# A change to a kernel

A Trainium2 kernel in raw Bass. Each change is traced through the code before it is run; then its result is given, and at the end why.

## The inputs

From the reference program:

~~~python
kernel_name = 'mk_conv_attn_hybrid_d2_conv_nchw128_r2_04ec46'
~~~

The reference program's inputs, by name, type and shape:

~~~text
x: float32 [8, 64, 32, 32]
L0_conv_offset_w: float32 [18, 64, 3, 3]
L0_conv_offset_b: float32 [18]
L0_conv_weight: float32 [64, 64, 3, 3]
L0_conv_bias: float32 [64]
L1_attn_w_q: float32 [1024, 64]
L1_attn_w_k: float32 [1024, 64]
L1_attn_w_v: float32 [1024, 64]
L1_attn_w_o: float32 [64, 1024]
L1_ffn_sigma: float32 [16]
L1_ffn_phi: float32 [2048, 16]
L1_ffn_M_u: float32 [4, 3, 64, 64]
L1_ffn_M_phi_plus: float32 [4, 16, 64, 64]
L1_ffn_M_phi_minus: float32 [4, 16, 64, 64]
L1_ffn_log_weights: float32 [4]
L1_ffn_gumbel: float32 [4]
~~~

## The kernel

This version passes the check below. Parts that the changes do not touch are left out, as marked.

~~~python
from contextlib import ExitStack
import numpy as np
import concourse.bass as bass
from concourse import mybir
F32 = mybir.dt.float32
BF16 = mybir.dt.bfloat16
F32R = mybir.dt.float32r
I32 = mybir.dt.int32
ALU = mybir.AluOpType
ACT = mybir.ActivationFunctionType
AX = mybir.AxisListType
P = 128
B, C, H, W = 8, 64, 32, 32
S = H * W
G = B // 2
NT = S // P
# ... lines 17 to 19 left out
NCH = -(-PIX // P)
# ... lines 21 to 25 left out
HB = 512
MASKED = -1.0e30
# ... lines 28 to 37 left out
def wait_apart(eng, sem, value, apart):
    eng.wait_ge(sem, value)
    eng.sem_inc(apart, 1)
def open_memory(nc, ctx, stage):
    def sb(name, shape, dt=F32):
        return ctx.enter_context(nc.sbuf_tensor(f"{stage}_{name}", shape, dt))
# ... lines 44 to 48 left out
def offsets_stage(nc, m, d):
    with ExitStack() as ctx:
        sb, ps, sem = open_memory(nc, ctx, "offsets")
# ... lines 52 to 64 left out
        offS = sb("offS", [36, S])
# ... lines 66 to 78 left out
        s_const = sem("const")
        s_w = sem("w")
        s_zero = sem("zero")
        s_dve = sem("dve")
        s_apart = sem("apart")
# ... lines 84 to 97 left out
        with nc.Block() as block:
            @block.vector
            def _(dve):
                dve.memset(xpad[:, :, :], 0.0).then_inc(s_zero, 1)
                dve.memset(offw[:, :, :], 0.0).then_inc(s_zero, 1)
                dve.memset(zrow[:, :], 0.0).then_inc(s_zero, 1)
# ... lines 104 to 108 left out
        with nc.Block() as block:
            @block.sync
            def _(sp):
                for g in range(G):
                    sp.dma_start(m.X[:, g, :], d.x[2 * g:2 * g + 2].rearrange("b c h w -> (b c) (h w)")).then_inc(s_x, 16)
                sp.dma_start(pair_avg[:, :], d.pair_avg).then_inc(s_const, 16)
# ... lines 115 to 117 left out
                sp.dma_start(base[:, :, :, :], d.base).then_inc(s_const, 16)
                sp.dma_start(rowbase[:, :], d.rowbase).then_inc(s_const, 16)
                sp.dma_start(m.ident[:, :], d.ident).then_inc(s_const, 16)
                sp.wait_ge(s_zero, 3)
                for corner in range(4):
                    shift = HP * (corner // 2) + corner % 2
                    for n, first in ((FRONT - shift, 0), (shift, FRONT - shift + B * PIX)):
                        if n:
                            sp.dma_start(d.table[first:first + n, corner, :], zrow[0:n, :]).then_inc(s_ends, 16)
# ... lines 127 to 142 left out
                sp.wait_ge(s_const, 64)
            @block.vector
            def _(dve):
                do = Chain(dve, s_dve)
                dve.wait_ge(s_x, 16 * G)
                for g in range(G):
                    for h in range(2):
                        ins = dve.bn_stats(stats[:, g, h, :], m.X[:, g, h * HB:(h + 1) * HB])
# ... lines 151 to 160 left out
                do(dve.tensor_tensor(var[:, :], mv[:, :, 1], dev[:, :], ALU.add))
                dve.sem_inc(s_sq, 1)
                dve.wait_ge(s_avg, 2)
                do(dve.tensor_scalar(var[:, :], psA[:, G:2 * G], GN_EPS, None, ALU.add))
# ... lines 165 to 167 left out
                dve.wait_ge(s_const, 64)
                N = 11
                with dve.Fori(0, G) as g:
                    step = Chain(dve, s_dve, g * N + do.n)
                    dve.wait_ge(s_pixps, 3 * g + 3)
                    dve.tensor_scalar(xpad[:, 1:H + 1, 1:W + 1], m.X[:, g, :].rearrange("p (h w) -> p h w", h=H),
# ... lines 174 to 176 left out
                    step(dve.tensor_tensor(at[:, :, :, :, :].rearrange("p t b k y -> p (t b k y)"),
                                           psT[:, 0:NT * 36],
                                           base[:, :, :, :].rearrange("p t b o -> p (t b o)"), ALU.add))
# ... lines 180 to 189 left out
                    step(dve.tensor_scalar(near_, far_, -1.0, 1.0, ALU.mult, ALU.add))
# ... lines 191 to 197 left out
                    step(dve.scalar_tensor_tensor(
                        out=idxf[:, g, :, :, :].rearrange("p t b k -> p (t b k)"),
                        in0=fl[:, :, :, :, 0].rearrange("p t b k -> p (t b k)"), scalar=float(HP),
                        in1=fl[:, :, :, :, 1].rearrange("p t b k -> p (t b k)"), op0=ALU.mult, op1=ALU.add))
# ... lines 202 to 204 left out
                do(dve.tensor_tensor(flat, flat, rowbase[:, :], ALU.add))
                do(dve.tensor_copy(m.IDX[:, :, :, :].rearrange("p n b k -> p (n b k)"), flat))
            @block.tensor
            def _(pe):
                pe.wait_ge(s_const, 64)
# ... lines 210 to 214 left out
                with pe.Fori(0, G) as g:
# ... lines 216 to 234 left out
                    wait_apart(pe, s_offread, g + 1, s_apart)
# ... lines 236 to 239 left out
            def _(act):
# ... lines 241 to 243 left out
                with act.Fori(0, G) as g:
# ... lines 245 to 248 left out
                    for k, w, n in ((0, 4, P), (1, 4, P), (2, 1, P), (2, 1, PIX - (NCH - 1) * P)):
# ... lines 250 to 253 left out
                        first = 4 * k if n == P else NCH - 1
                        ins = act.activation(pixT[0:n, first:first + w, :].rearrange("p a b -> p (a b)"),
                                             psP[0:n, k, (first % 4) * P:(first % 4 + w) * P], ACT.Copy)
                        if k < 2 or n < P:
                            ins.then_inc(s_pixT, 1)
def deform_stage(nc, m, d):
    with ExitStack() as ctx:
        sb, ps, sem = open_memory(nc, ctx, "deform")
# ... lines 262 to 296 left out
        s_apart = sem("apart")
# ... lines 298 to 315 left out
        with nc.Block() as block:
# ... lines 317 to 335 left out
            def _(pool):
                with pool.Fori(0, G * NT) as it:
                    for r in range(2):
                        wait_apart(pool, s_gfree[r], it + 1, s_apart)
                        pool.tensor_copy(idx[:, r, :], m.IDX[:, it, r, :]).then_inc(s_idx, 1)
                        wait_apart(pool, s_idx, 2 * it + r + 1, s_apart)
# ... lines 342 to 347 left out
            def _(dve):
# ... lines 349 to 353 left out
                with dve.Fori(0, G) as g:
                    with dve.Fori(0, NT) as t:
                        for r in range(2):
# ... lines 357 to 362 left out
                            step(dve.tensor_tensor(half[:, :, :, :].rearrange("p k q c -> p k (q c)"),
                                                   gat[:, r, :, 0:2, :].rearrange("p k q c -> p k (q c)"),
                                                   gat[:, r, :, 2:4, :].rearrange("p k q c -> p k (q c)"), ALU.add))
                            dve.sem_inc(s_gfree[r], 1)
                            dve.wait_ge(s_smpT, 2 * it + r + 1)
                            dve.tensor_tensor(smp[:, r, :].rearrange("p (k c) -> p k c", k=K2), half[:, :, 0, :],
                                              half[:, :, 1, :], ALU.add).then_inc(s_smp, 1)
# ... lines 370 to 375 left out
                        dve.sem_inc(s_apart, 1)
# ... lines 377 to 379 left out
                        step(dve.tensor_scalar(var[:, :], mv[:, :, 1], LN_EPS, None, ALU.add))
# ... lines 381 to 391 left out
            def _(pe):
                pe.wait_ge(s_w, 48)
                with pe.Fori(0, G * NT) as it:
# ... lines 395 to 411 left out
                    wait_apart(pe, s_xn, it + 1, s_apart)
# ... lines 413 to 416 left out
            def _(act):
                with act.Fori(0, G) as g:
                    with act.Fori(0, NT) as t:
                        it = g * NT + t
                        act.wait_ge(s_res, 2 * it + 2)
                        act.activation(xs[:, :], m.X[:, g, bass.ds(t * P, P)], ACT.Copy).then_inc(s_xs, 1)
# ... lines 423 to 431 left out
                            act.activation(m.T[:, g * 2 + (r + 1), t, :], psR[:, r, 0:C], ACT.Copy).then_inc(s_out, 1)
                        act.wait_ge(s_var, it + 1)
                        act.activation(std[:, :], var[:, :], ACT.Sqrt).then_inc(s_std, 1)
                        act.wait_ge(s_xnT, it + 1)
                        act.wait_ge(s_st, 16 * it + 16)
                        act.activation(xT[0:C, :, :], psX[0:C, :, :], ACT.Copy).then_inc(s_xh, 1)
STEPS = [(0,), (3,), (1,), (2,), (4, 5), (7, 6)]
NS = len(STEPS)
UNITS = {
    0: [[("rope", 0), ("max", 7)], [("max", 6), ("rope", 1)], [("rope", 2), ("max", 5, 1)], [("max", 4, 0), ("rope", 3)],
        [("max", 3, 2), ("v", 0)], [("row",), ("out",), ("v", 1)]],
    1: [[("max", 7)], [("max", 6)], [("max", 5)], [("max", 4, 0), ("max", 2)], [("max", 3, 1)], [("row",), ("out",)]],
}
LAST_MAX = [[u for units in UNITS[h] for u in units if u[0] == "max"][-1] for h in range(2)]
FIRST_MAX = [[u for units in UNITS[h] for u in units if u[0] == "max"][0] for h in range(2)]
BODY_HEADS = 4
UPPER_AT = {1: 0, 2: 1, 3: 2, 4: 3}
SLOTS = 3
PV_LAG = 2
PV_AT = {(0, "end"): -2, (1, "before"): -1, (2, "end"): 0, (3, "end"): 1, (4, "end"): 2, (5, "end"): 3}
LEAVE_AT = 1
ORDER = [(h, j, u) for h in range(BODY_HEADS) for j in range(NS) for u in [("S", j)] + UNITS[h % 2][j]]
AHEAD = [(2, NS - 1, ("rope", r)) for r in range(4)] + [(2, NS - 1, ("v", 0)), (2, NS - 1, ("v", 1))] + \
        [(3, NS - 1, u) for units in UNITS[1] for u in units if u[0] in ("max", "row")]
N_BODY, N_AHEAD = len(ORDER), len(AHEAD)
assert N_BODY % SLOTS == 0
BY_ACT = ("S", "row")
def reads_before(units, n, by_act):
    return sum((u[0] in BY_ACT) == by_act for _, _, u in units[:n])
ACT_AHEAD, DVE_AHEAD = reads_before(AHEAD, N_AHEAD, True), reads_before(AHEAD, N_AHEAD, False)
ACT_BODY, DVE_BODY = reads_before(ORDER, N_BODY, True), reads_before(ORDER, N_BODY, False)
def columns(step):
    tiles = STEPS[step]
    if len(tiles) == 1:
        width = S - P * tiles[0]
        lead = HB - width // 2 if width > HB else 0
        return lead, [(tiles[0], P * tiles[0], lead, lead + width)]
    if tiles[0] > tiles[1]:
        return P, [(tiles[0], S - 2 * P, 0, 2 * P), (tiles[1], P * tiles[1], 2 * P, 2 * P + S - P * tiles[1])]
    first = S - P * tiles[0]
    return 0, [(tiles[0], P * tiles[0], 0, first), (tiles[1], P * tiles[1], first, first + S - P * tiles[1])]
def by_bank(first, end):
    return [(max(first, c), min(end, c + HB)) for c in range(0, S, HB) if max(first, c) < min(end, c + HB)]
def widths(step):
    return sum(S - P * j for j in STEPS[step])
def places(kind):
    return [i for i, (_, _, u) in enumerate(ORDER) if u[0] == kind]
def attention_stage(nc, m, d):
    NIT = B * HEADS // BODY_HEADS
    CB = HEADS // BODY_HEADS
    poff, pstep, ptot = {}, [], 0
    for tiles in STEPS:
        if tiles[0] % 4 == 3:
            ptot += P
        pstep.append(ptot)
        for j in tiles:
            poff[j] = ptot
            ptot += S - P * j
    with ExitStack() as ctx:
        sb, ps, sem = open_memory(nc, ctx, "attention")
        xb = sb("xb", [P, 2, S], F32R)
        wt = sb("wt", [P, 2, 2, 5, P], F32R)
        wo = sb("wo", [E + 1, HEADS, E + 1])
        cosT = sb("cosT", [P, S])
        sinT = sb("sinT", [P, S])
        KA = sb("KA", [P, 4, S], F32R)
        QA = sb("QA", [P, 4, S], F32R)
        KB = sb("KB", [P, 4, S], F32R)
        QB = sb("QB", [P, 4, S], F32R)
        tA = sb("tA", [P, 2, HB])
        tB = sb("tB", [P, 2, HB])
        qk = sb("qk", [P, 2, HB])
        probs = sb("probs", [P, 2, S])
        probs_h = sb("probs_h", [P, ptot], F32R)
        probs_l = sb("probs_l", [P, ptot], F32R)
        Vh = sb("Vh", [P, 2, NT, 2, E + 1], F32R)
        Vl = sb("Vl", [P, 2, NT, 2, E], F32R)
        yT = sb("yT", [E + 1, 2, S])
        scaled = sb("scaled", [P, NT, C])
        mx = sb("mx", [P, 2, NT])
# ... lines 512 to 519 stand in the diff
        s_init = sem("init")
        s_zero = sem("zero")
        s_ones = sem("ones")
        s_apart = sem("apart")
        s_in = [sem("in0"), sem("in1")]
        s_full = sem("full")
        s_act = sem("act")
        s_dve = sem("dve")
        s_hi = sem("hi")
        s_pv = sem("pv")
        s_lo = sem("lo")
        s_sum = sem("sum")
        s_H = sem("H")
        s_dup = sem("dup")
        s_L = sem("L")
        s_low = sem("low")
        s_rec = sem("rec")
        s_mx = sem("mx")
        s_y = sem("y")
        with nc.Block() as block:
            @block.sync
            def _(sp):
                sp.wait_ge(s_init, 4)
                for h in range(2):
# ... lines 544 to 550 stand in the diff
                pool.memset(Vh[:, :, :, :, :].bitcast(F32), 1.0).then_inc(s_init, 1)
                pool.memset(Vl[:, :, :, :, :].bitcast(F32), 0.0).then_inc(s_init, 1)
                pool.memset(wo[:, :, :], 0.0).then_inc(s_init, 1)
                pool.wait_ge(s_init, 3)
                pool.memset(wo[E:E + 1, :, E:E + 1], 1.0).then_inc(s_init, 1)
                pool.wait_ge(s_init, 4)
                pool.memset(probs_l[:, :].bitcast(F32), 0.0).then_inc(s_ones, 1)
                pool.memset(probs_h[:, :].bitcast(F32), 1.0).then_inc(s_ones, 1)
                pool.wait_ge(s_ones, 2)
                for j in (3, 7):
                    pool.memset(probs_h[:, poff[j] - P:poff[j]].bitcast(F32), 0.0).then_inc(s_ones, 1)
            @block.vector
            def _(dve):
                for t in (QB, KB):
                    dve.memset(t[E:P, 0:4:2, :].bitcast(F32), 0.0)
                    dve.memset(t[0:E, 1:4:2, :].bitcast(F32), 0.0).then_inc(s_zero, 1)
                dve.wait_ge(s_zero, 2)
                dve.memset(KB[E:E + 2, 0:4:2, :].bitcast(F32), 1.0)
# ... lines 569 to 575 stand in the diff
        def v_columns(slot):
            return pss[:, slot, :].rearrange("p (t b a e) -> p t b a e", t=4, b=2, a=2)[:, :, 1, :, :]
        with nc.Block() as block:
            @block.sync
            def _(sp):
                def load(r, image, pair):
                    sp.dma_start(xb[:, r, :].bitcast(F32), d.xn[image]).then_inc(s_in[r], 16)
                    sp.dma_start(wt[:, r, :, :, :].rearrange("p s a n -> p (s a n)").bitcast(F32),
                                 d.wsplit[pair].rearrange("p s n -> p (s n)")).then_inc(s_in[r], 16)
                def copy(pp, w, done):
                    sp.wait_ge(s_H, done)
                    for n in range(2):
                        rows, others = slice(E * n, E * n + E), slice(E * (1 - n), E * (1 - n) + E)
                        src = (KA, QA)[w][rows, 2 * pp + n, :]
                        dst = KB[rows, 2 * pp + n, :] if w == 0 else QA[others, 2 * pp + n, :]
                        sp.dma_start(dst.bitcast(F32), src.bitcast(F32)).then_inc(s_dup, 16)
                load(0, 0, 0)
                load(1, 0, 1)
                for w in range(2):
                    copy(0, w, 2 * w + 4)
                sp.wait_ge(s_full, 6)
                load(0, 0, 2)
                v1, v0 = [i for i, (_, _, u) in enumerate(ORDER) if u == ("v", 1)]
                with sp.Fori(0, B) as b:
                    with sp.Fori(0, CB) as c:
                        it = b * CB + c
                        for pp, last_v in ((1, v1), (0, v0)):
                            for w in range(2):
                                copy(pp, w, 8 * it + (4 * (2 - pp) + 2 * w + 4))
                            sp.wait_ge(s_full, it * N_BODY + (N_AHEAD + last_v + 1))
                            cc = c + (2 - pp)
                            load(pp, (b + cc // CB) % B, (cc % CB) * 2 + pp)
                sp.wait_ge(s_in[0], 32 * NIT + 64)
                sp.wait_ge(s_in[1], 32 * NIT + 32)
                sp.wait_ge(s_dup, 64 * (2 * NIT + 1))
            @block.tensor
            def _(pe):
                def unit(h, u, slot, it, head=None):
                    kind = u[0]
                    out = pss[:, slot, :]
                    nh = (h + 1) % BODY_HEADS
                    pp = 1 - h // 2
                    if kind == "S":
                        j = u[1]
                        if j == 0:
                            pe.wait_ge(s_L, 4 * (2 * it + h // 2) + 4)
                            pe.wait_ge(s_act, it * ACT_BODY + (ACT_AHEAD + ROW_READ[h]))
                        for kt_, q0, c0, c1 in columns(j)[1]:
                            for a, (kt, qt) in enumerate(((KA, QA), (KB, QB))):
                                for p0, p1 in by_bank(c0, c1):
# ... lines 626 to 632 stand in the diff
                            pe.wait_ge(s_dup, 64 * (2 * it + (h + 1) // 2) + 64)
                            pe.wait_ge(s_L, 4 * (2 * it + (h + 1) // 2) + 2)
                        first = 0
                        for i in u[1:]:
# ... lines 637 to 647 stand in the diff
                            ins = pe.matmul(out[0:2, i * P:(i + 1) * P], mx_b[:, nh % 2, i, :], identb[:, :],
                                            start=True, stop=True)
                    elif kind == "rope":
                        w, c = divmod(u[1], 2)
                        if u[1] == 0:
                            pe.wait_ge(s_in[pp], 32 * (it + 1 + h // 2))
                        for a in range(2):
                            for part in range(2):
                                ins = pe.matmul(out[:, a * HB:(a + 1) * HB], wt[:, pp, part, 2 * (1 - w) + a, :],
                                                xb[:, pp, c * HB:(c + 1) * HB], start=(part == 0), stop=(part == 1))
                    elif kind == "v":
                        for t in range(4):
                            tok = (4 * u[1] + t) * P
                            for part in range(2):
                                ins = pe.matmul(out[:, 2 * t * P:2 * (t + 1) * P], xb[:, pp, tok:tok + P],
                                                wt[:, pp, part, 3:5, :].rearrange("p a n -> p (a n)"),
                                                start=(part == 0), stop=(part == 1))
                    elif kind == "out":
                        project(out, (h - 1) % 2, BODY_HEADS * it + h + 1, head)
                        return
                    ins.then_inc(s_full, 1)
                def project(out, buffer, count, head):
                    pe.wait_ge(s_y, count)
                    for t in range(NT):
                        ins = pe.matmul(out[:, t * P:t * P + E + 1], yT[:, buffer, t * P:(t + 1) * P], wo[:, head, :],
                                        start=True, stop=True)
                    ins.then_inc(s_full, 1)
                keys = [kt_ for tiles in STEPS for kt_ in tiles]
                last_key = [kt_ for kt_ in keys if kt_ < 4][-1], keys[-1]
                def pv(it, h, j):
                    pe.wait_ge(s_lo, BODY_HEADS * NS * it + NS * h + j + 3 + NS)
                    if j == 0 and (h >= 0):
                        pe.wait_ge(s_y, BODY_HEADS * it + h + 1)
                    for kt_ in STEPS[j]:
                        q = poff[kt_] - P * kt_
                        for a, (v, cols, pr) in enumerate(((Vh, E + 1, probs_h), (Vl, E, probs_h), (Vh, E + 1, probs_l))):
                            for c0, c1 in by_bank(P * kt_, S):
                                c0 = min(c0, c1 - 2 * P)
                                ins = pe.matmul(psY[0:cols, c0:c1], v[:, (h % BODY_HEADS) // 2, kt_, h % 2, :], pr[:, q + c0:q + c1],
                                                start=(a == 0 and j == 0),
                                                stop=(a == 2 and kt_ == last_key[c1 // HB - 1]),
                                                skip_group_check=True)
                    ins.then_inc(s_pv, 1)
                def pv_due(it, n, place):
                    h, j, _ = ORDER[n]
                    if (j, place) in PV_AT:
                        step = PV_AT[j, place]
                        pv(it, h - (step < 0), step % NS)
                for n, (h, _, u) in enumerate(AHEAD):
                    if n >= SLOTS:
                        by_act = AHEAD[n - SLOTS][2][0] in BY_ACT
                        pe.wait_ge(s_act if by_act else s_dve, reads_before(AHEAD, n - SLOTS, by_act) + 1)
                    unit(h, u, n % SLOTS, -1)
                    if u == ("v", 1):
                        for j in range(NS - PV_LAG):
                            pv(0, -1, j)
                with pe.Fori(0, B) as b:
                    with pe.Fori(0, CB) as c:
                        it = b * CB + c
                        for n, (h, j, u) in enumerate(ORDER):
                            pv_due(it, n, "before" if u[0] == "S" else None)
                            if n >= SLOTS:
                                by_act = ORDER[n - SLOTS][2][0] in BY_ACT
                                count = reads_before(ORDER, n - SLOTS, by_act) + 1
                                pe.wait_ge(s_act if by_act else s_dve,
                                           it * (ACT_BODY if by_act else DVE_BODY) + ((ACT_AHEAD if by_act else DVE_AHEAD) + count))
                            elif n == 0:
                                pe.wait_ge(s_act, it * ACT_BODY + ACT_AHEAD)
                                pe.wait_ge(s_dve, it * DVE_BODY + DVE_AHEAD)
                            unit(h, u, (N_AHEAD + n) % SLOTS, it, (BODY_HEADS * c + HEADS - 1) % HEADS if h == 0 else BODY_HEADS * c + (h - 1))
                            pv_due(it, n, "after" if u[0] == "S" else None)
                            pv_due(it, n, "end" if n + 1 == N_BODY or ORDER[n + 1][2][0] == "S" else None)
                for j in range(NS - PV_LAG, NS):
                    pv(NIT, -1, j)
                pe.wait_ge(s_act, NIT * ACT_BODY + ACT_AHEAD)
                pe.wait_ge(s_dve, NIT * DVE_BODY + DVE_AHEAD)
                project(pss[:, 0, :], 1, BODY_HEADS * NIT + 1, HEADS - 1)
            @block.scalar
            def _(act):
                def leave(it, h):
                    act.wait_ge(s_pv, BODY_HEADS * NS * it + NS * h + 2 * NS)
                    act.activation(yT[:, h % 2, :], psY[0:E + 1, :], ACT.Copy).then_inc(s_y, 1)
                def unit(h, u, slot, n, it):
                    nh = (h + 1) % BODY_HEADS
                    pp = 1 - h // 2
                    if u[0] == "S":
                        j = u[1]
                        width = widths(j)
                        lead, _ = columns(j)
                        act.wait_ge(s_full, n + 1)
                        act.wait_ge(s_lo, BODY_HEADS * NS * it + NS * h + j + 1 + NS)
                        act.activation(probs[:, j % 2, 0:width], pss[:, slot, lead:lead + width], ACT.Exp,
                                       scale=float(E) ** -0.5)
                        act.wait_ge(s_pv, BODY_HEADS * NS * it + NS * h + j + 1)
                        act.activation(probs_h[:, pstep[j]:pstep[j] + width], pss[:, slot, lead:lead + width], ACT.Exp,
                                       scale=float(E) ** -0.5).then_inc(s_act, 1)
                    if u[0] == "row":
                        row = 0 if nh % 2 else E
                        act.wait_ge(s_full, n + 1)
                        act.activation(QB[row:row + 2, nh, :], pss[0:2, slot, :], ACT.Copy, scale=-1.0).then_inc(s_act, 1)
                    if u[0] == "v":
                        act.wait_ge(s_full, n + 1)
                        act.activation(Vh[:, pp, 4 * u[1]:4 * u[1] + 4, :, 0:E],
                                       v_columns(slot), ACT.Copy).then_inc(s_hi, 1)
                def upper(r, R, pp):
                    w, c = divmod(r, 2)
                    dst, cols = (KA, QA)[w], slice(c * HB, (c + 1) * HB)
                    act.wait_ge(s_sum, R + r + 3)
                    act.activation(dst[0:E, 2 * pp, cols], qk[0:E, r % 2, :], ACT.Copy)
                    act.activation(dst[E:P, 2 * pp + 1, cols], qk[E:P, r % 2, :], ACT.Copy).then_inc(s_H, 1)
                for n, (h, _, u) in enumerate(AHEAD):
                    if n in (4, 5):
                        for r in (2 * (n - 4), 2 * (n - 4) + 1):
                            upper(r, 0, 0)
                    unit(h, u, n % SLOTS, n, -1)
                with act.Fori(0, NIT) as it:
                    for n, (h, j, u) in enumerate(ORDER):
                        unit(h, u, (N_AHEAD + n) % SLOTS, it * N_BODY + (N_AHEAD + n), it)
                        if u[0] == "S" and j == LEAVE_AT:
                            leave(it, h - 1)
                        if (n + 1 == N_BODY or ORDER[n + 1][2][0] == "S") and h % 2 == 0 and j in UPPER_AT:
                            upper(UPPER_AT[j], 8 * it + (4 if h == 0 else 8), 1 - h // 2)
                leave(NIT, -1)
            @block.vector
            def _(dve):
                def add_out(slot, image, before):
                    out = pss[:, slot, :].rearrange("p (t c) -> p t c", t=NT)
                    dve.reciprocal(rec[:, :], out[:, :, E]).then_inc(s_rec, 1)
                    dve.wait_ge(s_rec, 2 * before + 1)
                    dve.tensor_tensor(scaled[:, :, :], out[:, :, 0:E], rec[:, :].unsqueeze(2).to_broadcast([P, NT, E]),
                                      ALU.mult).then_inc(s_rec, 1)
                    dve.wait_ge(s_rec, 2 * before + 2)
                    dve.sem_inc(s_dve, 1)
                    t = m.T[:, image, :, :].rearrange("p t c -> p (t c)")
                    dve.tensor_tensor(t, t, scaled[:, :, :].rearrange("p t c -> p (t c)"), ALU.add)
                def unit(h, u, slot, n, R, hi, image=None, before=None):
                    nh = (h + 1) % BODY_HEADS
                    pp = 1 - h // 2
                    if u[0] not in BY_ACT:
                        dve.wait_ge(s_full, n + 1)
# ... lines 788 to 795 stand in the diff
                        r = u[1]
                        cols = slice((r % 2) * HB, (r % 2 + 1) * HB)
                        dve.wait_ge(s_sum, R + r + 1)
                        dve.tensor_tensor(tA[:, r % 2, :], pss[:, slot, 0:HB], cosT[:, cols], ALU.mult)
                        dve.tensor_tensor(tB[:, r % 2, :], pss[:, slot, HB:2 * HB], sinT[:, cols],
                                          ALU.mult).then_inc(s_dve, 1)
                    if u[0] == "v":
                        tiles = slice(4 * u[1], 4 * u[1] + 4)
                        dve.wait_ge(s_hi, hi)
                        dve.tensor_tensor(Vl[:, pp, tiles, :, :],
                                          v_columns(slot),
                                          Vh[:, pp, tiles, :, 0:E].bitcast(F32), ALU.subtract).then_inc(s_dve, 1)
                    if u[0] == "out":
                        add_out(slot, image, before)
                def split_maxima(h, seen, before):
                    nh = (h + 1) % BODY_HEADS
                    dve.wait_ge(s_dve, seen)
                    dve.tensor_copy(mx_b[:, nh % 2, :, 0], mx[:, nh % 2, :]).then_inc(s_mx, 1)
                    dve.wait_ge(s_mx, before + 1)
                    dve.tensor_tensor(mx_b[:, nh % 2, :, 1], mx[:, nh % 2, :], mx_b[:, nh % 2, :, 0],
                                      ALU.subtract).then_inc(s_mx, 1)
                for n, (h, _, u) in enumerate(AHEAD):
                    unit(h, u, n % SLOTS, n, 0, u[1] + 1 if u[0] == "v" else 0)
                    if u == LAST_MAX[1]:
                        split_maxima(h, DVE_AHEAD, 0)
                with dve.Fori(0, B) as b:
                    with dve.Fori(0, CB) as c:
                        it = b * CB + c
                        for n, (h, j, u) in enumerate(ORDER):
                            parts = sum(v[0] in ("v",) for _, _, v in ORDER[:n]) + 1
                            unit(h, u, (N_AHEAD + n) % SLOTS, it * N_BODY + (N_AHEAD + n), 8 * it + (4 if h < 2 else 8),
                                 4 * it + (2 + parts), b + (c + CB - 1) // CB if h == 0 else b + 1,
                                 BODY_HEADS * it + h)
                            if u == LAST_MAX[h % 2]:
                                split_maxima(h, it * DVE_BODY + (DVE_AHEAD + MAX_READ[h]), 2 * BODY_HEADS * it + 2 * h + 2)
                            if n + 1 == N_BODY or ORDER[n + 1][2][0] == "S":
                                at = reads_before(ORDER, ORDER.index((h, j, ("S", j))), True) + 1
                                dve.wait_ge(s_act, it * ACT_BODY + (ACT_AHEAD + at))
                                cols = slice(pstep[j], pstep[j] + widths(j))
                                dve.tensor_tensor(probs_l[:, cols], probs[:, j % 2, 0:widths(j)],
                                                  probs_h[:, cols].bitcast(F32), ALU.subtract).then_inc(s_lo, 1)
                dve.wait_ge(s_full, N_AHEAD + N_BODY * NIT + 1)
                add_out(0, B, BODY_HEADS * NIT)
            @block.gpsimd
            def _(pool):
                def add(r, read, R):
                    pool.wait_ge(s_dve, read)
                    pool.tensor_tensor(qk[:, r % 2, :], tA[:, r % 2, :], tB[:, r % 2, :], ALU.add).then_inc(s_sum, 1)
                def lower(r, R, pp):
                    w, c = divmod(r, 2)
                    cols = slice(c * HB, (c + 1) * HB)
                    pool.wait_ge(s_H, R + r + 3)
                    pool.wait_ge(s_sum, R + min(r + 2, 4) + 2)
                    for n in range(2):
                        rows, others = slice(E * n, E * n + E), slice(E * (1 - n), E * (1 - n) + E)
                        slot = 2 * pp + n
                        dst, up = (KA[others, slot, cols], KA) if w == 0 else (QB[rows, slot, cols], QA)
                        pool.tensor_tensor(dst, qk[rows, r % 2, :], up[rows, slot, cols].bitcast(F32),
                                           ALU.subtract).then_inc(s_low, 1)
                        pool.wait_ge(s_low, 2 * R + 2 * r + n + 1)
                    pool.sem_inc(s_L, 1)
                def pair(reads, R, pp):
                    add(0, reads[0], R)
                    add(1, reads[1], R)
                    for r in range(4):
                        lower(r, R, pp)
                        if r < 2:
                            add(r + 2, reads[r + 2], R)
                pair(range(1, 5), 0, 0)
                ropes = places("rope")
                with pool.Fori(0, NIT) as it:
                    for k in range(2):
                        reads = [it * DVE_BODY + (DVE_AHEAD + reads_before(ORDER, n, False) + 1) for n in ropes[4 * k:4 * k + 4]]
                        pair(reads, 8 * it + (4 if k == 0 else 8), 1 - k)
def after(h, kind, by_act, back=0):
    n = [i for i, (hh, _, u) in enumerate(ORDER) if hh == h % BODY_HEADS and u[0] == kind][-1]
    return reads_before(ORDER, n + 1, by_act) - ((ACT_BODY if by_act else DVE_BODY) if h < 0 else 0)
ROW_READ = [after(h - 1, "row", True) for h in range(BODY_HEADS)]
MAX_READ = [after(h, "max", False) for h in range(BODY_HEADS)]
SEGMENTS = [(0, 64, 3), (64, 128, 2), (128, 256, 1), (256, 512, 0)]
LN_AT = 8
PHI = HB + 2 * P
def spectral_stage(nc, m, d):
    with ExitStack() as ctx:
        sb, ps, sem = open_memory(nc, ctx, "spectral")
# ... lines 881 to 899 left out
        s_zero = sem("zero")
        s_dve = sem("dve")
        s_apart = sem("apart")
        s_sq = sem("sq")
        s_ex = sem("ex")
        def norm(dve, g, count):
# ... lines 906 to 910 left out
            dve.sem_inc(s_apart, 1)
# ... lines 912 to 915 left out
            step(dve.tensor_scalar(var[:, :, :], mv[:, :, :, 1], LN_EPS, None, ALU.add))
# ... lines 917 to 927 left out
        with ExitStack() as pre:
# ... lines 929 to 946 left out
            with nc.Block() as block:
# ... lines 948 to 965 left out
                def _(pool):
                    pool.memset(mixu[:, :, :, :, :], 0.0).then_inc(s_zero, 1)
                    pool.wait_ge(s_w, 16 * 6)
                    pool.wait_ge(s_zero, 1)
                    for n in range(2 * NSC):
# ... lines 971 to 973 left out
                        pool.tensor_tensor(part[:, odd], mp[:, i], mm[:, i], ALU.subtract if odd else ALU.add).then_inc(s_part, 1)
# ... lines 975 to 988 left out
                def _(dve):
# ... lines 990 to 996 left out
                    do(dve.tensor_tensor(lw[:, :], lw[:, :], gum[:, :], ALU.add))
                    do(dve.tensor_reduce(top[:, 0:1], lw[:, :], AX.X, ALU.max))
# ... lines 999 to 1001 left out
                    do(dve.tensor_reduce(top[:, 0:1], soft[:, :], AX.X, ALU.add))
                    do(dve.reciprocal(top[:, 1:2], top[:, 0:1]))
                    do(dve.tensor_scalar(soft[:, :], soft[:, :], top[:, 1:2], None, ALU.mult))
                    do(dve.tensor_reduce(top[:, 0:1], soft[:, :], AX.X, ALU.max))
# ... lines 1006 to 1011 left out
                    do(dve.tensor_tensor(w[:, :], w[:, :], soft[:, :], ALU.add))
                    dve.wait_ge(s_zero, 1)
# ... lines 1014 to 1019 left out
                    for n in range(2 * NSC):
                        i, odd = divmod(n, 2)
                        dve.wait_ge(s_part, n + 1)
                        if i:
                            dve.scalar_tensor_tensor(out=cum[:, odd], in0=part[:, odd], scalar=w[:, i:i + 1],
                                                     in1=cum[:, odd], op0=ALU.mult, op1=ALU.add).then_inc(s_cum, 1)
                        else:
                            dve.tensor_scalar(cum[:, odd], part[:, odd], w[:, 0:1], None, ALU.mult).then_inc(s_cum, 1)
                        if odd:
                            if i:
                                do(dve.scalar_tensor_tensor(out=cumu[:, :, :], in0=mu[:, i], scalar=w[:, i:i + 1],
                                                            in1=cumu[:, :, :], op0=ALU.mult, op1=ALU.add))
# ... lines 1032 to 1042 left out
        uT = sb("uT", [P, 2 + S])
# ... lines 1044 to 1057 left out
        s_full = sem("full")
# ... lines 1059 to 1068 left out
        with nc.Block() as block:
# ... lines 1070 to 1074 left out
            def _(dve):
                dve.memset(uT[:, 0:2], 0.0).then_inc(s_zero, 1)
                dve.sem_inc(s_full, 8)
# ... lines 1078 to 1081 left out
        with nc.Block() as block:
            @block.sync
            def _(sp):
                with sp.Fori(0, G) as g:
                    for k in range(KF):
                        sp.wait_ge(s_full, 64 * g + 4 * k + 4)
# ... lines 1088 to 1105 left out
            def _(pe):
                with pe.Fori(0, G) as g:
                    def conv(k):
                        pe.wait_ge(s_tz[k % 2], 64 * KF // 2 * g + 64 * (k // 2) + 64)
                        for e in range(4):
# ... lines 1111 to 1114 left out
                            for n, (x, y) in enumerate(((0, 0), (0, 1), (1, 0))):
                                for a in range(4):
                                    first = min(P * a, HB - 2 * P)
                                    lag = off + first - P * a
                                    ins = pe.matmul(psE[:, e, first:HB], up[:, x, src, a, :],
                                                    tz[:, k % 2, y, odd, lag:lag + HB - first],
                                                    start=(n == 0 and a == 0), stop=(n == 2 and a == 3))
                            ins.then_inc(s_full, 1)
                    def mix_in(k):
                        pe.wait_ge(s_lo, 64 * g + 4 * k + 8)
                        for odd in range(2):
                            for c, (lo, hi, scales) in enumerate(SEGMENTS):
                                for p in ((slice(0, 2),) if hi - lo <= P else (slice(0, 1), slice(1, 2))):
                                    ins = pe.matmul(segment(c)[:, 2 * p.start:2 * p.stop, :],
                                                    mix[:, k, scales, odd, :, :].rearrange("p a c -> p (a c)"),
                                                    eo[:, k % 2, odd, p, :, lo:hi].rearrange("q a b n -> q (a b) n"),
                                                    start=False, stop=(k == KF - 1 and odd == 1), skip_group_check=True)
# ... lines 1132 to 1146 left out
                    for c, (lo, hi, scales) in enumerate(SEGMENTS):
                        for p in range(2):
                            for b in range(2):
                                for i in range(3):
                                    f = 2 + p - i + 2 * lo
                                    pe.matmul(segment(c)[:, 2 * p + b, :], mixu[:, b, scales, i, :],
                                              uT[:, f:f + 2 * (hi - lo) - 1:2],
                                              start=(i == 0 and b == 0 and (p == 0 or c == 3) and c != 1), stop=False,
                                              skip_group_check=True)
                    pe.wait_ge(s_traw, g + 1)
                    for c, (lo, hi, scales) in enumerate(SEGMENTS):
                        for p in range(2):
                            for b in range(2):
                                for t in range(lo // C, hi // C):
                                    pe.matmul(segment(c, slice(0, C))[:, 2 * p + b, C * t - lo:C * t - lo + C],
                                              traw[:, t, b, :], m.ident[:, p:P:2], start=False, stop=False,
                                              skip_group_check=True)
# ... lines 1164 to 1171 left out
            def _(act):
                with act.Fori(0, G) as g:
                    act.wait_ge(s_uTps, g + 1)
                    act.activation(uT[:, 2:2 + S], psE[:, 0:2, :].rearrange("p a n -> p (a n)"), ACT.Copy).then_inc(s_uT, 1)
# ... lines 1176 to 1178 left out
                    for k in range(KF):
                        act.wait_ge(s_mix, KF * g + k + 1)
                        for e in range(4):
                            act.wait_ge(s_full, 64 * g + 4 * k + e + 9)
# ... lines 1183 to 1192 left out
            def _(dve):
                with dve.Fori(0, G) as g:
# ... lines 1195 to 1212 left out
                    for c, (lo, hi, _) in enumerate(SEGMENTS):
                        ins = dve.tensor_tensor(
                            fin[:, :, lo:hi, :].rearrange("c b n a -> c a b n"),
                            segment(c, slice(0, C)).rearrange("p (a b) n -> p a b n", a=2),
                            low[:, 4 * lo:4 * hi].rearrange("p (a b n) -> p a b n", a=2, b=2), ALU.add)
                    ins.then_inc(s_fin, 1)
def program(nc, a, out):
# ... lines 1220 to 1226 left out
    d.perm, d.masks = a["perm"], a["masks"]
    d.table = nc.dram_tensor("table", (FRONT + B * PIX, 4, C), F32).ap()
    d.xn = nc.dram_tensor("xn", (B, P, S), F32).ap()
# ... lines 1230 to 1232 left out
    with ExitStack() as ctx:
        sb, ps, sem = open_memory(nc, ctx, "kept")
        m.ident = sb("ident", [P, P])
        m.T = sb("T", [P, B + 1, NT, C])
        with ExitStack() as conv:
            sbc, _, _ = open_memory(nc, conv, "conv")
            m.X = sbc("X", [P, G, S])
# ... lines 1240 to 1245 left out
def constants():
# ... lines 1247 to 1256 left out
    theta = (np.arange(S, dtype=f)[:, None] * angle[None, :]).astype(np.float64)
# ... lines 1258 to 1265 left out
    masks = np.zeros((P, 2, P), f)
    masks[:, 0] = np.where(p[None, :] > p[:, None], MASKED, 0)
    masks[:, 1] = np.where(p[:, None] > p[None, :], MASKED, 0)
    return dict(
        pair_avg=np.where(p[:, None] // 2 == p[None, :] // 2, 0.5, 0).astype(f),
        base=base.reshape(P, NT, 2, 18), rowbase=np.repeat(rowbase, P, 0), ident=np.eye(P, dtype=f),
        cos=np.ascontiguousarray(cos[feat // 2]), sin=np.ascontiguousarray(sign * sin[feat // 2]), perm=perm, masks=masks)
def layouts(i):
# ... lines 1274 to 1279 left out
    phi = i["L1_ffn_phi"][:S].reshape(HB, 2, KF).transpose(2, 1, 0)
# ... lines 1281 to 1303 left out
~~~

## The check

Each version is built for the chip and then run in the instruction-level simulator with its race detector on. The run must end, and the outputs must be finite and agree with the reference within bounds. A version can fail by a data race, a semaphore race, a deadlock, NaN or inf, wrong values, a read of memory that it has not written, or a refusal by the build. The simulator fills memory that was never written with NaN and refuses most reads of bytes that still belong to an earlier tile.

## Change 1, to the kernel above

~~~diff
--- before.py
+++ after.py
@@ -512,8 +512,10 @@
         mx_b = sb("mx_b", [P, 2, NT, 2], BF16)
         rec = sb("rec", [P, NT])
         identb = sb("identb", [P, P], BF16)
-        mask_f = sb("mask_f", [P, 2, P])
-        mask_b = sb("mask_b", [P, 2, P], BF16)
+        mask_f = sb("mask_f", [P, P])
+        mask_b = sb("mask_b", [P, P], BF16)
+        mask_q = sb("mask_q", [P, S])
+        masked = sb("masked", [P, S], BF16)
         pss = ps("pss", [P, SLOTS, S])
         psY = ps("psY", [P, S])
         s_const = sem("const")
@@ -544,7 +546,8 @@
                     sp.dma_start(wo[0:E, h::2, 0:E], d.wo[E * h:E * h + E]).then_inc(s_const, 16)
                 sp.dma_start(cosT[:, :], d.cos).then_inc(s_const, 16)
                 sp.dma_start(sinT[:, :], d.sin).then_inc(s_const, 16)
-                sp.dma_start(mask_f[:, :, :], d.masks).then_inc(s_const, 16)
+                sp.dma_start(mask_q[:, S - P:S], d.masks[:, 0, :]).then_inc(s_const, 16)
+                sp.dma_start(mask_f[:, :], d.masks[:, 1, :]).then_inc(s_const, 16)
                 sp.wait_ge(s_const, 80)
             @block.gpsimd
             def _(pool):
@@ -569,7 +572,8 @@
                 dve.memset(KB[0:2, 1:4:2, :].bitcast(F32), 1.0).then_inc(s_zero, 1)
                 dve.tensor_copy(identb[:, :], m.ident[:, :]).then_inc(s_zero, 1)
                 dve.wait_ge(s_const, 80)
-                dve.tensor_copy(mask_b[:, :, :], mask_f[:, :, :]).then_inc(s_zero, 1)
+                dve.memset(mask_q[:, 0:S - P], 0.0).then_inc(s_zero, 1)
+                dve.tensor_copy(mask_b[:, :], mask_f[:, :]).then_inc(s_zero, 1)
                 dve.sem_inc(s_lo, 2 + NS)
                 dve.sem_inc(s_sum, 2)
                 dve.sem_inc(s_H, 2)
@@ -626,7 +630,7 @@
                                     pe.matmul(out[:, p0:p1], kt[:, h, P * kt_:P * kt_ + P],
                                               qt[:, h, q0 + p0 - c0:q0 + p1 - c0], start=(a == 0), stop=(a == 1))
                             d0 = c0 + P * kt_ - q0
-                            ins = pe.matmul(out[:, d0:d0 + P], identb[:, :], mask_b[:, 1, :], start=False, stop=True,
+                            ins = pe.matmul(out[:, d0:d0 + P], identb[:, :], mask_b[:, :], start=False, stop=True,
                                             skip_group_check=True)
                     elif kind == "max":
                         if u == FIRST_MAX[h % 2]:
@@ -637,11 +641,9 @@
                             width = (i + 1) * P
                             for p0, p1 in by_bank(first, first + width):
                                 p1 = max(p1, p0 + 2 * P)
-                                pe.matmul(out[:, p0:p1], QA[:, nh, i * P:(i + 1) * P], KA[:, nh, p0 - first:p1 - first],
-                                          start=True, stop=True)
+                                ins = pe.matmul(out[:, p0:p1], QA[:, nh, i * P:(i + 1) * P],
+                                                KA[:, nh, p0 - first:p1 - first], start=True, stop=True)
                             first += width
-                            ins = pe.matmul(out[:, first - P:first], identb[:, :], mask_b[:, 0, :],
-                                            start=False, stop=True, skip_group_check=True)
                     elif kind == "row":
                         pe.wait_ge(s_mx, 2 * BODY_HEADS * it + 2 * h + 4)
                         for i in range(NT):
@@ -788,8 +790,10 @@
                     if u[0] == "max":
                         first = 0
                         for i in u[1:]:
-                            ins = dve.tensor_reduce(mx[:, nh % 2, i:i + 1], pss[:, slot, first:first + (i + 1) * P], AX.X,
-                                                    ALU.max)
+                            ins = dve.tensor_tensor_reduce(
+                                masked[:, 0:(i + 1) * P], pss[:, slot, first:first + (i + 1) * P],
+                                mask_q[:, S - (i + 1) * P:S], 1.0, 2 * MASKED, ALU.add, ALU.max,
+                                accum_out=mx[:, nh % 2, i:i + 1])
                             first += (i + 1) * P
                         ins.then_inc(s_dve, 1)
                     if u[0] == "rope":
~~~

### Trace

1. Hunks in order.
   - Allocation: `mask_f` and `mask_b` shrink from `[P, 2, P]` to `[P, P]`. New are `mask_q` `[P, S]` fp32 and `masked` `[P, S]` bf16.
   - Init, sync: the one mask DMA becomes two, `mask_q[:, S - P:S]` and `mask_f[:, :]`, each `then_inc(s_const, 16)`. `sp.wait_ge(s_const, 80)` stays.
   - Init, vector: a memset of `mask_q[:, 0:S - P]` with +1 on `s_zero`, and a copy `mask_b <- mask_f`.
   - PE, unit "S": the diagonal mask operand becomes `mask_b[:, :]`.
   - PE, unit "max": the identity-by-mask matmul is removed, and `ins` is now the score matmul.
   - DVE, unit "max": `tensor_reduce` becomes `tensor_tensor_reduce`, which adds `mask_q`, writes `masked` and puts the maximum in `mx`.

2. Space. Per partition, `mask_f` goes from 1024 to 512 bytes and `mask_b` from 512 to 256. `mask_q` adds 4096 and `masked` adds 2048. The net growth is 6144 - 768 = 5376 bytes. The largest tensors are xb 8192, wt 10240, KA/QA/KB/QB 65536, cosT/sinT 8192, tA/tB/qk 12288, and probs 8192. `ptot` is 4608 + 256 = 4864, so probs_h/probs_l take 38912. Vh is 8320, Vl 8192, yT 8192 and scaled 2048. wo depends on `HEADS`, whose line is left out. With wo excluded, these come to about 178,300 bytes. T has (B+1)·NT·C = 9·8·64 fp32 = 18432 bytes, and ident 512. The known part is then about 197,300 bytes. mx 64, mx_b 64, rec 32, identb 256, mask_f/mask_b 768 and the new 6144 bring it to about 204,600. The Trainium skill (SBUF page) gives about 208 KiB usable, which is 212,992. wo takes HEADS·65·4 bytes: 2080 for 8 heads, 4160 for 16. The total cannot be closed because `HEADS` is unseen, but either count appears to fit.

3. Count on `s_const`. The wo loop `for h in range(2)` issues 2 DMAs; cosT and sinT make 4; the old mask DMA makes 5. 5 × 16 = 80, which agrees with the old wait. Now there are `mask_q` (5th) and `mask_f` (6th), so the total is 96. Both `sp.wait_ge(s_const, 80)` and `dve.wait_ge(s_const, 80)` are unchanged. No printed line in this stage waits for 96.

4. Does 80 name a definite set of five transfers? The sync engine issues all six back to back after `sp.wait_ge(s_init, 4)`, with no wait between them. The skill's DMA page says completion is not FIFO per issuing engine, and that with transfers in flight sharing one semaphore, the increments of a later one can fill the count of an earlier one. Five full increments can therefore come from any five of the six, or from partial counts of all. For example, wo h=0, wo h=1, cosT, mask_q and mask_f give 80 while sinT (1024 × 4 × 128 = 512 KiB) is still landing. Alternatively the first five give 80 and mask_f is missing. The wait can be met by different increments, and the sixth increment of 16 is not ordered with either wait. This is a semaphore race on every run, since the code forces nothing else.

5. What follows the bad wait on DVE? First comes the memset of `mask_q[:, 0:896]`, disjoint from the DMA target 896:1024. Then comes `tensor_copy(mask_b, mask_f)`. It reads bytes written by the sixth DMA, with only the 80 wait before it. In issue order that DMA is exactly the one not covered. So there is also a data race on `mask_f`, and possibly a read of unwritten bytes (NaN in the simulator). It depends on the same wait and lies one memset and one copy behind it.

6. Does the extra +1 on `s_zero` disturb a count? The printed wait is `dve.wait_ge(s_zero, 2)`, earlier on the same queue and before the extra increment. No later printed wait on this semaphore appears in the stage, so nothing shifts.

7. PE "max" after the removal. For i=7, width is 1024, by_bank gives (0,512) and (512,1024), and `ins` is the second matmul; `then_inc(s_full, 1)` rides on it. For ("max",4,0), i=4 covers 0:640. Its pieces are (0,512) and (512,640), the latter widened to 768. Then i=0 has first=640 and writes 640:896 with `start=True`. Columns 640:768 are overwritten by the later matmul on the same queue, and PE writes land in issue order. The old code had the same overlap. `ins` is always bound, and no wait was removed.

8. Mask values on DVE. For i=4 the slice is `mask_q[:, 384:1024]`: zeros in 384:896 and the causal tile in the last 128. `masks[:, 0]` holds MASKED where key > query partition, with the query on the partitions, as the score matmul places it. The maximum starts at 2·MASKED = -2e30, finite in fp32 and below any real score. The accumulator `mx` is fp32, and bf16 is only the discarded elementwise output. One input is in PSUM and the other in SBUF, which is within the rule of one PSUM tensor input. The values are right.

9. `masked` as scratch. ("max",4,0) writes 0:640 and then 0:128 by two DVE instructions with no wait between. Elsewhere the code orders a DVE overwrite, as with `dve.wait_ge(s_zero, 2)` before the memset of ones in KB. The skill says the DRAIN makes no same-engine read-after-write safe, and it does not say how two writes are ordered. Nothing reads `masked`, so values are unaffected. A write-after-write report remains possible, but only in the second block, after the init waits.

10. Ranking. The `s_const` wait of 80 against 96 is certain and sits in the init block, before any use of `masked`. It would first show as a wait that different increments can meet. The data race on `mask_f` is its direct consequence and the nearest rival, and the scratch overwrite is later and less certain. The version is expected to fail with a semaphore race.

Verdict before the run: it fails with a semaphore race (chance of passing: 3 in 100).

### Result

The version failed with a semaphore race.

~~~text
SemaphoreRace: SP (I-959) waits for semaphore $145 attention_const >= 80, which can be met by SP (I-923) (incremented it to 16), SP (I-924) (incremented it to 32), SP (I-925) (incremented it to 48), SP (I-926) (incremented it to 64), SP (I-927) (incremented it to 80) and also by SP (I-924) (incremented it to 32), SP (I-925) (incremented it to 48), SP (I-926) (incremented it to 64), SP (I-927) (incremented it to 80), SP (I-928) (incremented it to 96): on hardware the wait may pass after either.
~~~

## Trying a fix

Steps 3 and 4 found it: I-923 to I-928 are the six DMAs bringing `attention_const` to 96, while SP's I-959 waits for 80. The DVE wait, step 5, has the same slip. Both need 96. Step 9's unordered overwrites of `masked` are mended by reducing in place in PSUM.

~~~diff
--- before.py
+++ after.py
@@ -516,5 +516,4 @@
         mask_b = sb("mask_b", [P, P], BF16)
         mask_q = sb("mask_q", [P, S])
-        masked = sb("masked", [P, S], BF16)
         pss = ps("pss", [P, SLOTS, S])
         psY = ps("psY", [P, S])
@@ -549,5 +548,5 @@
                 sp.dma_start(mask_q[:, S - P:S], d.masks[:, 0, :]).then_inc(s_const, 16)
                 sp.dma_start(mask_f[:, :], d.masks[:, 1, :]).then_inc(s_const, 16)
-                sp.wait_ge(s_const, 80)
+                sp.wait_ge(s_const, 96)
             @block.gpsimd
             def _(pool):
@@ -572,5 +571,5 @@
                 dve.memset(KB[0:2, 1:4:2, :].bitcast(F32), 1.0).then_inc(s_zero, 1)
                 dve.tensor_copy(identb[:, :], m.ident[:, :]).then_inc(s_zero, 1)
-                dve.wait_ge(s_const, 80)
+                dve.wait_ge(s_const, 96)
                 dve.memset(mask_q[:, 0:S - P], 0.0).then_inc(s_zero, 1)
                 dve.tensor_copy(mask_b[:, :], mask_f[:, :]).then_inc(s_zero, 1)
@@ -792,5 +791,5 @@
                         for i in u[1:]:
                             ins = dve.tensor_tensor_reduce(
-                                masked[:, 0:(i + 1) * P], pss[:, slot, first:first + (i + 1) * P],
+                                pss[:, slot, first:first + (i + 1) * P], pss[:, slot, first:first + (i + 1) * P],
                                 mask_q[:, S - (i + 1) * P:S], 1.0, 2 * MASKED, ALU.add, ALU.max,
                                 accum_out=mx[:, nh % 2, i:i + 1])
~~~

With 96, all six transfers must land, so one set of increments meets each wait and `mask_f` is complete before its copy. The masked scores go back into their own fp32 PSUM columns; tiles of one unit are disjoint, and PE reuses the slot only after `s_dve`. Removing `masked` frees 2048 bytes. The remaining risks are the build's acceptance of the aliased PSUM output and the unseen space total. Chance of passing: 82 in 100.

The patched version passed the check.

The pass confirms that 96 on both waits, with the in-place reduction, ends the semaphore race and keeps the outputs in bounds; it was not run on a chip. The raised waits cure the reported fault. The patch gives up the bf16 scratch `masked`, so the elementwise sums overwrite the scores in PSUM. No run tested that hunk alone, so it is not proven that the overlap of step 9 would have been reported.

## Why change 1 failed

The rule: when increments come from transfers that nothing orders among themselves, a wait names a definite set only if its count needs them all. An increment that the wait did not count must be ordered after the wait, or after the increments that it counted. The sixth transfer is ordered after neither.

Before the change, five DMAs made exactly 80, so the same two waits needed every one.

A chip could be harmed. The DMA page of the Trainium skill says that completion is not FIFO per issuing engine, and that transfers in flight on one semaphore can fill each other's count. `tensor_copy(mask_b[:, :], mask_f[:, :])` could then copy stale bytes, and a late `sinT` or `wo` could be read too early (not run).

The trace in hindsight. The forecast of a semaphore race was right. Steps 3 and 4 decided it, with 6 × 16 = 96 against two waits for 80 and "any five of the six". Step 2 left the space total open because `HEADS` is unseen; the message reports no space refusal, and the patched version, 2048 bytes smaller, passed.

The `mask_f` race of step 5 is closed in the patched version by the 96. The overlap of step 9 is gone as well, because each `i` of a unit writes back to its own columns of the PSUM slot.

To carry over. When a change adds or splits a DMA that increments a shared semaphore, recount the total of all increments and compare it with every wait on that semaphore, on every engine. A wait meant to cover all of several unordered DMAs must equal their full total, counted on from what the semaphore already holds.
